# A change to a kernel

A Trainium2 kernel in raw Bass. Each change is traced through the code before it is run; then its result is given, and at the end why.

## The inputs

The reference program's inputs, by name, type and shape:

~~~text
L0_attn_x: float32 [32, 256, 128]
L0_attn_Wq: float32 [128, 128]
L0_attn_bq: float32 [128]
L0_attn_Wk: float32 [128, 128]
L0_attn_bk: float32 [128]
L0_attn_Wv: float32 [128, 128]
L0_attn_bv: float32 [128]
L0_attn_Wo: float32 [128, 128]
L0_attn_bo: float32 [128]
L0_ffn_gate_w: float32 [8, 128]
L0_ffn_gate_b: float32 [8]
L0_ffn_w1: float32 [8, 512, 128]
L0_ffn_b1: float32 [8, 512]
L0_ffn_w2: float32 [8, 128, 512]
L0_ffn_b2: float32 [8, 128]
L1_attn_W_qkv: float32 [128, 384]
L1_attn_b_qkv: float32 [384]
L1_attn_ln_w: float32 [128]
L1_attn_ln_b: float32 [128]
L1_ffn_shared_w1: float32 [512, 128]
L1_ffn_shared_w2: float32 [128, 512]
L1_ffn_experts_w1: float32 [8, 512, 128]
L1_ffn_experts_w2: float32 [8, 128, 512]
L1_ffn_gate_w: float32 [8, 128]
~~~

## The kernel

This version passes the check below. Parts that the changes do not touch are left out, as marked.

~~~python
import concourse.bass as bass
from concourse import mybir
from contextlib import ExitStack
F32 = mybir.dt.float32
BF16 = mybir.dt.bfloat16
U32 = mybir.dt.uint32
I32 = mybir.dt.int32
ALU = mybir.AluOpType
ACT = mybir.ActivationFunctionType
AX = mybir.AxisListType
P = 128
B, S, D = 32, 256, 128
T = B * S
TT = 512
# ... lines 15 to 20 left out
HID = 512
HC = HID // P
# ... lines 23 to 33 left out
RND = 8
NB0 = -(-(NS + E - 1) // RND) * RND
NB1 = -(-(TOPK * NS + E - 1) // RND) * RND
# ... lines 37 to 48 left out
def beyond(t, ahead, n):
    return isinstance(t, int) and t + ahead >= n
def started(t, k):
    return not isinstance(t, int) or t >= k
# ... lines 53 to 63 left out
        ins = dve.bn_stats(st[:, j, :], rows[:, j, :])
# ... lines 65 to 68 left out
        ins = dve.bn_aggr(mv[:, j, :], st[:, j, :])
    return ins
def inverse_deviation(pool, mv, rstd, eps, mhalf, added, count):
    pool.tensor_tensor(rstd, mv[:, :, 1], eps[:], ALU.add).then_inc(added, 1)
    pool.wait_ge(added, count + 1)
    return pool.tensor_tensor(rstd, rstd, mhalf[:], ALU.pow)
def layer_kernel(nc, x, Wq, bq, Wk, bk, Wv, bv, Wo, bo, gate0_w, gate0_b, w1_0, b1_0, w2_0, b2_0,
# ... lines 76 to 90 left out
    with ctx:
        def sb(name, shape, dt=F32, c=ctx):
            return c.enter_context(nc.sbuf_tensor(name, shape, dt))
        def pb(name, shape, c, dt=F32):
            return c.enter_context(nc.psum_tensor(name, shape, dt))
        def sem(name):
            return ctx.enter_context(nc.semaphore(name))
        settled = sem("settled")
        ident = sb("ident", [P, P])
# ... lines 100 to 121 left out
        eb0 = sb("eb0", [P, NB0 + RND], I32)
        eb1 = sb("eb1", [P, NB1 + RND], I32)
# ... lines 124 to 129 left out
        def routing_tiles(pre, stack, top):
            r = Routing()
            r.lg = sb(pre + "_lg", [P, SUB, E], F32, stack)
            r.oh = [sb(f"{pre}_oh{i}", [P, SUB, E], F32, stack) for i in range(top)]
            r.hit = sb(pre + "_hit", [P, SUB, E], F32, stack) if top > 1 else r.oh[0]
            r.lg2 = sb(pre + "_lg2", [P, SUB, E], F32, stack) if top > 1 else None
            r.m = [sb(f"{pre}_m{i}", [P, SUB], F32, stack) for i in range(top)]
            r.c = [sb(f"{pre}_c{i}", [P, SUB], F32, stack) for i in range(top)]
            r.rowf = sb(pre + "_rowf", [P, SUB], F32, stack)
            r.rk = sb(pre + "_rk", [P, SUB, E], F32, stack)
            r.pick = sb(pre + "_pick", [P, SUB, E], F32, stack)
            return r
        def first_of_largest(dve, link, lg, oh, m, c, n):
            link(dve.tensor_reduce(m, lg[:], AX.X, ALU.max))
            link(dve.tensor_tensor(oh[:], lg[:], m.unsqueeze(2).broadcast_to([P, n, E]), ALU.is_equal))
            link(dve.tensor_tensor(oh[:], oh[:], prio[:].unsqueeze(1).broadcast_to([P, n, E]), ALU.mult))
            link(dve.tensor_reduce(c[:], oh[:], AX.X, ALU.max))
            link(dve.tensor_tensor(oh[:], oh[:], c[:].unsqueeze(2).broadcast_to([P, n, E]), ALU.is_equal))
# ... lines 148 to 154 left out
        def assign_rows(dve, link, rt, pG, free, rows):
            for j in range(SUB):
                link(dve.tensor_copy(rt.rk[:, j, :], free[:]))
                link(dve.tensor_tensor(free[:], free[:], pG[:, 1, 0, j * E:(j + 1) * E], ALU.add))
            link(dve.tensor_tensor(rt.rk[:], rt.rk[:], pG[:, 0, 0, :].rearrange("p (n e) -> p n e", e=E), ALU.add))
            for oh, row in zip(rt.oh, rows):
                link(dve.tensor_tensor(rt.pick[:], oh[:], rt.rk[:], ALU.mult))
                link(dve.tensor_reduce(rt.rowf[:], rt.pick[:], AX.X, ALU.add))
                link(dve.tensor_copy(row, rt.rowf[:]))
        LINKS0 = 5 + 2 * SUB + 1 + 3
        with ExitStack() as ph:
# ... lines 166 to 177 left out
            pX = pb("pX", [P, TT], ph)
            pQ = pb("pQ", [P, TT], ph)
            pK = pb("pK", [P, TT], ph)
            pV = pb("pV", [P, SUB, D], ph)
            pL = pb("pL", [P, SUB, E], ph)
            pW = pb("pW", [P, 4, P], ph)
            pG = pb("pG", [P, 2, 2, SUB * E], ph)
# ... lines 185 to 212 left out
            def _(sp):
# ... lines 214 to 221 left out
                def store_norm(t, s):
                    sp.dma_start(xn0_d[:, bass.ds(t * SUB, SUB), :], xn[:, s, :, :]).then_inc(a_xnd[s], 16)
                def body(t, q):
# ... lines 225 to 227 left out
                    sp.dma_start(xt[:, q, :, :], x_v[:, bass.ds(t * SUB, SUB), :]).then_inc(a_x[q], 16)
# ... lines 229 to 235 left out
            def _(pool):
                pool.memset(ones[:], 1.0).then_inc(a_const, 1)
                pool.memset(ident[:], 0.0).then_inc(a_const, 1)
# ... lines 239 to 244 left out
                for m in (ident, identb):
# ... lines 246 to 277 left out
                def body(t, s):
                    third_part(t, s, 0)
                    third_part(t, s, 1)
                    if not beyond(t, 3, NT):
# ... lines 282 to 286 left out
            def _(dve):
# ... lines 288 to 299 left out
                def norm(t, q):
# ... lines 301 to 305 left out
                    dve.tensor_copy(xn[:, s, :, D:DR].bitcast(U32),
                                    dest0[:, bass.ds(t * SUB, SUB)].unsqueeze(2))
# ... lines 308 to 311 left out
                def body(t, q):
# ... lines 313 to 317 left out
                    if not beyond(t, 2, NT):
                        norm(t + 2, (q + 2) % 4)
                    dve.wait_ge(a_v, t + 1)
                    dve.tensor_tensor(V[:, bass.ds(t * SUB, SUB), :], pV[:],
                                      bv_bc[:].unsqueeze(1).broadcast_to([P, SUB, D]), ALU.add)
                    dve.tensor_tensor(rt.lg[:], pL[:],
                                      gb_bc[:].unsqueeze(1).broadcast_to([P, SUB, E]), ALU.add)\
# ... lines 325 to 331 left out
                    if not beyond(t, 3, NT):
                        statistics(t + 3, (q + 3) % 4)
                def assign(t):
                    dve.wait_ge(a_cnt, t + 1)
                    assign_rows(dve, chain(dve, a_route, LINKS0 * t + 5), rt, pG, rows0,
                                [row0[:, bass.ds(t * SUB, SUB)]])
# ... lines 338 to 346 left out
            def _(pe):
                pe.wait_ge(a_w, 16 * WLOADS)
                pe.wait_ge(a_const, 7 + E)
                for n in range(4):
                    ins = nc.tensor.transpose(pW[:, n, :], wload[:, n, :], ident[:])
                ins.then_inc(a_wT, 1)
                for n in range(2):
                    ins = nc.tensor.transpose(pG[:, 0, n, 0:E], gload[:, n, :], ident[0:E, 0:E])
                ins.then_inc(a_wT, 1)
                pe.wait_ge(a_wTs, 3)
                def transpose(t, s):
                    pe.wait_ge(a_xn, t + 1)
                    if started(t, 1):
                        pe.wait_ge(a_xT, t)
                    for j in range(SUB):
                        ins = nc.tensor.transpose(pX[:, j * P:(j + 1) * P], xn[:, s, j, 0:D], ident[:])
                    ins.then_inc(a_tr, 1)
# ... lines 364 to 385 left out
            def _(act):
                def copy_x(t, s):
                    act.wait_ge(a_tr, t + 1)
                    if started(t, 2):
                        act.wait_ge(a_v, t - 1)
                    act.copy(xnT[:, s, :], pX[:]).then_inc(a_xT, 1)
                act.wait_ge(a_w, 16 * WLOADS)
                def body(t, s):
                    if not is_last(t, NT):
                        copy_x(t + 1, 1 - s)
# ... lines 396 to 400 left out
                    for n, (ps, bias) in enumerate(((pQ, bqc), (pK, bkc))):
                        act.wait_ge(a_q, 2 * t + n + 1)
                        act.activation(qf[:, n, :], ps[:], ACT.Identity, bias=bias[:]).then_inc(a_qf, 1)
                        act.activation(parts[:, s, n, 0, :], ps[:], ACT.Identity, bias=bias[:])\
# ... lines 405 to 407 left out
                def store(t, s):
                    for n, dst in enumerate((qs_d, ks_d)):
                        act.wait_ge(a_low, 2 * t + n + 1)
                        act.wait_ge(a_mid, 2 * t + n + 1)
                        act.dma_start(dst[:, :, bass.ds(t * TT, TT)].rearrange("a d t -> d a t"),
                                      parts[:, s, n, :, :]).then_inc(a_pd[s], 16)
                copy_x(0, 0)
# ... lines 415 to 425 left out
        def blocks(pre, calls, free, start, xs, eb, bs, nb, ph):
            fill = sb(pre + "fill", [P, E + SPARE, DR], F32, ph)
            cnt = sb(pre + "cnt", [P, E], F32, ph)
            need = sb(pre + "need", [P, E, NS * TOPK], F32, ph)
            nblk = sb(pre + "nblk", [P, E], F32, ph)
            end = [sb(f"{pre}end{i}", [P, E], F32, ph) for i in range(2)]
            past = sb(pre + "past", [P, nb, E], F32, ph)
            mine = sb(pre + "mine", [P, nb, E], F32, ph)
            first = sb(pre + "first", [P, nb, E], F32, ph)
            ebf = sb(pre + "ebf", [P, nb], F32, ph)
            bsf = sb(pre + "bsf", [P, nb], F32, ph)
            lanes = sb(pre + "lanes", [P, 1], F32, ph)
            padf = sb(pre + "padf", [P, E], F32, ph)
            pad = sb(pre + "pad", [P, E], U32, ph)
            def pad_steps(pool):
# ... lines 441 to 449 left out
                for e in range(E):
                    pool.indirect_dma_start(
                        out=xs, out_offset=bass.IndirectOffsetOnAxis(pad[:, e:e + 1], 0),
                        in_=fill[:, e, :], in_offset=None).then_inc(r_dma, 16)
                pool.wait_ge(r_dma, 16 * (E + 1) * (calls + 1))
            def table_steps(dve):
                link = chain(dve, r_link, calls * BLOCK_LINKS)
                dve.wait_ge(r_lane, calls + 1)
                link(dve.tensor_scalar(padf[:], free[:], lanes[:], None, ALU.add))
                dve.tensor_copy(pad[:], padf[:]).then_inc(r_pad, 1)
                link(dve.tensor_tensor(cnt[:], free[:], region[:], ALU.subtract))
                link(dve.tensor_tensor(need[:], cnt[:].unsqueeze(2).broadcast_to([P, E, NS * TOPK]),
                                       thr[:], ALU.is_gt))
                link(dve.tensor_reduce(nblk[:], need[:], AX.X, ALU.add))
                link(dve.tensor_copy(end[0][:], nblk[:]))
                cur, step = 0, 1
                while step < E:
                    a, b = end[cur], end[1 - cur]
                    dve.tensor_copy(b[:, 0:step], a[:, 0:step])
                    link(dve.tensor_tensor(b[:, step:], a[:, step:], a[:, 0:E - step], ALU.add))
                    cur, step = 1 - cur, 2 * step
                last = end[cur]
                link(dve.tensor_tensor(past[:], blk[:, 0:nb, :],
                                       last[:].unsqueeze(1).broadcast_to([P, nb, E]), ALU.is_ge))
                link(dve.tensor_reduce(ebf[:], past[:], AX.X, ALU.add))
                dve.memset(eb[:, nb:], 0)
                link(dve.tensor_scalar(eb[:, 0:nb], ebf[:], float(E - 1), None, ALU.min))
                dve.tensor_scalar(mine[:, :, 0:1], past[:, :, 0:1], -1.0, 1.0, ALU.mult, ALU.add)
                link(dve.tensor_tensor(mine[:, :, 1:E], past[:, :, 0:E - 1], past[:, :, 1:E], ALU.subtract))
                link(dve.tensor_tensor(nblk[:], last[:], nblk[:], ALU.subtract))
                link(dve.tensor_tensor(first[:], blk[:, 0:nb, :],
                                       nblk[:].unsqueeze(1).broadcast_to([P, nb, E]), ALU.subtract))
                link(dve.tensor_scalar(first[:], first[:], float(P), None, ALU.mult))
                link(dve.tensor_tensor(first[:], first[:], region[:].unsqueeze(1).broadcast_to([P, nb, E]),
                                       ALU.add))
                link(dve.tensor_tensor(first[:], first[:], mine[:], ALU.mult))
                link(dve.tensor_reduce(bsf[:], first[:], AX.X, ALU.add))
                link(dve.tensor_tensor(ebf[:], blk[:, 0:nb, 0], last[:, E - 1:E].broadcast_to([P, nb]),
                                       ALU.subtract))
                link(dve.tensor_scalar(ebf[:], ebf[:], float(P), float(E * REG), ALU.mult, ALU.add))
                link(dve.tensor_tensor(ebf[:], ebf[:], past[:, :, E - 1], ALU.mult))
                link(dve.tensor_tensor(bs[:], bsf[:], ebf[:], ALU.add))
            return pad_steps, table_steps
        with ExitStack() as ph:
# ... lines 494 to 504 left out
            R = sb("R", [P, 2, P], F32, ph)
# ... lines 506 to 508 left out
            pA = pb("pA", [P, 2, BG, P], ph)
            pB = pb("pB", [P, 2, 2, BG, P], ph)
            pO = pb("pO", [P, NBG, P], ph)
# ... lines 512 to 536 left out
            def _(sp):
                def load(h, s):
                    for i in range(NPART):
                        for j in range(NPART):
                            r = (NPART * i + j) * DK
                            sp.dma_start(qk[r:r + DK, s, 0, :], qs_d[i, bass.ds(h * DK, DK), :])\
                              .then_inc(b_qk[s], 16)
                    for i in range(NPART):
                        r = NPART * i * DK
                        sp.dma_start(qk[r:r + NPART * DK, s, 1, :],
                                     ks_d[:, bass.ds(h * DK, DK), :]).then_inc(b_qk[s], 16)
                def store(h, w, qh):
                    sp.wait_ge(b_oev, w + 1)
                    settle(sp, settled)
                    for c in range(BG):
                        sp.dma_start(oT_v[bass.ds(h, 1), :, :, c, qh, :].squeeze(0),
                                     Oev[32 * c:32 * c + DK, qh, :, :]).then_inc(b_od[qh], 16)
                def body(h, s):
# ... lines 555 to 557 left out
                    sp.dma_start(xr[:, s, :, :], xn0_d[:, bass.ds(h * SUB, SUB), :]).then_inc(b_xr[s], 16)
# ... lines 559 to 571 left out
            def _(pe):
# ... lines 573 to 582 left out
                def s2_group(n, u, s, j, g):
# ... lines 584 to 586 left out
                    for k in range(2):
                        for i, m in enumerate((mh, ml)):
                            nc.tensor.matmul(pB[:, g % 2, k, :, :], identb[:],
                                             m[:, j % 2, :].unsqueeze(1).broadcast_to([P, BG, P]),
# ... lines 591 to 646 left out
            def _(dve):
# ... lines 648 to 662 left out
                def part_sum(rows, g):
                    dve.tensor_reduce(Zg[:, :, g], rows.rearrange("p b q -> p q b"),
                                      AX.X, ALU.add).then_inc(b_part, 1)
# ... lines 666 to 674 left out
                def unit_sum(u, j):
# ... lines 676 to 678 left out
                    dve.tensor_reduce(Z[:], Zg[:], AX.X, ALU.add).then_inc(b_sum, 1)
# ... lines 680 to 683 left out
                def body(h, s):
                    if started(h, 2):
                        dve.wait_ge(b_sc[s], 32 * (h - s))
                    dve.tensor_copy(idx[:, s, :], row0[:, bass.ds(h * SUB, SUB)]).then_inc(b_idx, 1)
# ... lines 688 to 712 left out
            def _(act):
                def evac(h, qh):
# ... lines 715 to 718 left out
                    act.copy(Oev[:, qh, :, :], pO[:]).then_inc(b_oev, 1)
                def body(h, s):
                    if started(h, 2):
                        act.wait_ge(b_pv, 4 * (h - 1))
                    act.copy(Vh[:, s, :, :], V[:, :, bass.ds(h * DK, DK)]).then_inc(b_vh, 1)
# ... lines 724 to 739 left out
            def _(pool):
                def add_pairs(u, j):
# ... lines 742 to 744 left out
                    pool.tensor_tensor(pairs[:], Ex[:, j, 0:PAIRS, :], Ex[:, j, PAIRS:2 * PAIRS, :],
                                       ALU.add).then_inc(b_pair, 1)
                def body(h, s):
                    for j in range(4):
# ... lines 749 to 752 left out
                        pool.tensor_tensor(Ex[:, j, :, :], Ex[:, j, :, :],
                                           R[:, j % 2, :].unsqueeze(1).broadcast_to([P, B, P]),
# ... lines 755 to 759 left out
                        pool.indirect_dma_start(
                            out=xs0_d, out_offset=bass.IndirectOffsetOnAxis(idx[:, s, j:j + 1], 0),
# ... lines 762 to 767 left out
        w1T = sb("w1T", [P, 2 * E + 1, HID])
        w2T = sb("w2T", [P, 2 * E + 1, HC, D])
        b1c = sb("b1c", [P, E * HC])
# ... lines 771 to 778 left out
        with ExitStack() as ph:
            bo_bc = sb("bo_bc", [P, D], F32, ph)
            w1l = sb("w1l", [P, 4, HC, D], F32, ph)
            w2l = sb("w2l", [P, 4, HID], F32, ph)
            p1 = pb("p1", [P, 2, HID], ph)
            p2 = pb("p2", [P, 2, HC, D], ph)
            b1l = sb("b1l", [E * HC, P], F32, ph)
            pB1 = pb("pB1", [P, E * HC], ph)
            c_w = [sem(f"c_w{i}") for i in range(4)]
            c_b1 = sem("c_b1")
            c_b1T = sem("c_b1T")
            c_s = sem("c_s")
            c_tr = sem("c_tr")
            c_ev1 = sem("c_ev1")
            c_ev2 = sem("c_ev2")
            c_m = sem("c_m")
            SMALL = 8
            block = ph.enter_context(nc.Block())
            pad_steps, table_steps = blocks("r0", 0, rows0, T, xs0_d, eb0, bs0, NB0, ph)
            def groups(eng, one):
                for e in range(E):
                    one(e, e % 4, w1_0, w2_0, e)
                with eng.Fori(0, E // 4) as i:
                    for j in range(4):
                        one(E + 4 * i + j, j, w1_1, w2_1, 4 * i + j)
                one(2 * E, 0, None, None, 0)
            @block.sync
            def _(sp):
                sp.dma_start(b1l[:], b1_0.rearrange("e (c p) -> (e c) p", p=P)).then_inc(c_b1, 16)
                def one(k, s, w1, w2, e):
                    if started(k, 4):
                        sp.wait_ge(c_tr, k - 3)
                    a = sh_w1 if w1 is None else w1[e, :, :]
                    b = sh_w2 if w2 is None else w2[e, :, :]
                    sp.dma_start(w1l[:, s, :, :], a.rearrange("(c p) d -> p c d", p=P)).then_inc(c_w[s], 16)
                    sp.dma_start(w2l[:, s, :], b).then_inc(c_w[s], 16)
                groups(sp, one)
            @block.tensor
            def _(pe):
                def one(k, s, w1, w2, e):
                    pe.wait_ge(c_w[s], 8 * (k - s) + 32)
                    if started(k, 2):
                        pe.wait_ge(c_ev1, k - 1)
                        pe.wait_ge(c_ev2, k - 1)
                    for c in range(HC):
                        nc.tensor.transpose(p1[:, s % 2, c * P:(c + 1) * P], w1l[:, s, c, :], ident[:])
                        ins = nc.tensor.transpose(p2[:, s % 2, c, :], w2l[:, s, c * P:(c + 1) * P], ident[:])
                    ins.then_inc(c_tr, 1)
                groups(pe, one)
                pe.wait_ge(c_b1, 16)
                nc.tensor.transpose(pB1[:], b1l[:], ident[0:E * HC, 0:E * HC]).then_inc(c_b1T, 1)
            @block.scalar
            def _(act):
                act.dma_start(b2x[:], b2_0.partition_broadcast(P)).then_inc(c_s, 16)
                act.dma_start(bo_bc[:], bo.partition_broadcast(P)).then_inc(c_s, 16)
                act.dma_start(wqkv[:], W_qkv).then_inc(c_s, 16)
                act.dma_start(bqk1[:, 0:1], b_qkv[0:D].rearrange("(p a) -> p a", a=1)).then_inc(c_s, 16)
                act.dma_start(bqk1[:, 1:2], b_qkv[D:2 * D].rearrange("(p a) -> p a", a=1)).then_inc(c_s, 16)
                act.dma_start(bv1[:], b_qkv[2 * D:3 * D].partition_broadcast(P)).then_inc(c_s, 16)
                act.dma_start(lnw[:], ln_w.partition_broadcast(P)).then_inc(c_s, 16)
                act.dma_start(lnb[:], ln_b.partition_broadcast(P)).then_inc(c_s, 16)
                def one(k, s, w1, w2, e):
                    act.wait_ge(c_tr, k + 1)
                    act.copy(w1T[:, bass.ds(k, 1), :], p1[:, s % 2, :].unsqueeze(1)).then_inc(c_ev1, 1)
                groups(act, one)
                act.wait_ge(c_b1T, 1)
                act.copy(b1c[:], pB1[:])
            @block.vector
            def _(dve):
                table_steps(dve)
                def one(k, s, w1, w2, e):
                    dve.wait_ge(c_tr, k + 1)
                    dve.tensor_copy(w2T[:, bass.ds(k, 1), :, :], p2[:, s % 2, :, :].unsqueeze(1)).then_inc(c_ev2, 1)
                groups(dve, one)
                dve.wait_ge(c_s, 16 * SMALL)
                dve.tensor_tensor(b2x[:], b2x[:], bo_bc[:].unsqueeze(1).broadcast_to([P, E, D]), ALU.add)
            @block.gpsimd
            def _(pool):
                pad_steps(pool)
                link = chain(pool, c_m, 0)
                link(pool.memset(mdiag[:], 1.0))
                link(pool.memset(mcross[:], 1.0))
                link(pool.affine_select(out=mdiag[:], in_=mdiag[:], compare_op=ALU.is_ge, fill=0.0, base=0,
                                        pattern=[[1, P]], channel_multiplier=-1))
                link(pool.affine_select(out=mdiag[:], in_=mdiag[:], compare_op=ALU.is_ge, fill=0.0,
                                        base=SPAN - 1, pattern=[[-1, P]], channel_multiplier=1))
                link(pool.affine_select(out=mcross[:], in_=mcross[:], compare_op=ALU.is_ge, fill=0.0,
                                        base=SPAN - 1 - P, pattern=[[-1, P]], channel_multiplier=1))
        e_x = [sem(f"e_x{i}") for i in range(RND)]
# ... lines 868 to 876 stand in the diff
        def experts(pre, layer, xs, y, eb, bs, nb, k0):
# ... lines 878 to 889 stand in the diff
                block = ph.enter_context(nc.Block())
                loads = [0]
                def experts_of(eng, k):
                    loads[0] += 1
                    regs = [eng.alloc_register(f"{pre}e{loads[0]}_{j}") for j in range(RND + 2)]
                    eng.load(regs, eb[0:1, bass.ds(k, RND + 2)])
                    return [eng.snap(reg, donate=True, min_val=0, max_val=E - 1) for reg in regs]
                @block.sync
                def _(sp):
                    def body(k, q):
                        first = sp.value_load(bs[0:1, bass.ds(k, 1)], min_val=0, max_val=E * REG + (SPARE - 1) * P)
                        if started(k, RND):
                            sp.wait_ge(e_st[q], 16 // RND * (k0 + k - q))
                            settle(sp, settled)
                        sp.dma_start(xb[:, q, :], xs[bass.ds(first, P), :]).then_inc(e_x[q], 16)
                    sweep(sp, nb, body, RND)
                @block.gpsimd
                def _(pool):
                    def body(k, q):
                        pool.wait_ge(e_yb, k0 + k + 1)
                        settle(pool, settled)
                        pool.indirect_dma_start(
                            out=y, out_offset=bass.IndirectOffsetOnAxis(xb[:, q, D:DR].bitcast(U32), 0),
                            in_=yb[:, q, :], in_offset=None).then_inc(e_st[q], 16)
                    sweep(pool, nb, body, RND)
                    for q in range(RND):
                        pool.wait_ge(e_st[q], 16 // RND * (k0 + nb))
                @block.tensor
                def _(pe):
                    def transpose_x(k, q):
                        pe.wait_ge(e_x[q], 16 // RND * (k0 + k - q) + 16)
# ... lines 921 to 942 stand in the diff
                            ins = nc.tensor.matmul(pY[q % 2][:].unsqueeze(1), hT[:, q % 2, c, :],
                                                   w2L[:, bass.ds(e, 1), c, :],
                                                   start=(c == 0), stop=(c == HC - 1))
                        ins.then_inc(e_y, 1)
                    def body(k, q):
# ... lines 948 to 966 stand in the diff
                    def copy_x(k, q):
                        act.wait_ge(e_xp, k0 + k + 1)
# ... lines 969 to 1007 stand in the diff
                            dve.wait_ge(e_st[q], 16 // RND * (k0 + k - q))
                        if layer == 0:
                            ins = dve.tensor_tensor(yb[:, q, :].unsqueeze(1), pY[q % 2][:].unsqueeze(1),
                                                    b2x[:, bass.ds(e, 1), :], ALU.add)
                        else:
# ... lines 1013 to 1025 stand in the diff
            rt = routing_tiles("d", ph, TOPK)
            idx = sb("d_idx", [P, 4, TOPK, SUB], U32, ph)
            oT = sb("d_oT", [P, 2, TT], F32, ph)
            ye = sb("d_ye", [P, 2, SUB, D], F32, ph)
            acc = sb("d_acc", [P, 4, SUB, D], F32, ph)
            xn = sb("d_xn", [P, 4, TOPK, SUB, DR], F32, ph)
            xnT = sb("d_xnT", [P, 2, TT], F32, ph)
            st = sb("d_st", [P, SUB, 6], F32, ph)
            mv = sb("d_mv", [P, SUB, 2], F32, ph)
            rs = sb("d_rs", [P, SUB], F32, ph)
            st2 = sb("d_st2", [P, SUB, 6], F32, ph)
            mv2 = sb("d_mv2", [P, SUB, 2], F32, ph)
            rs2 = sb("d_rs2", [P, SUB], F32, ph)
            qkT = sb("d_qkT", [P, 2, TT], F32, ph)
            v = sb("d_v", [P, SUB, D], F32, ph)
            sm = sb("d_sm", [P, 2, 3, P], F32, ph)
            o = sb("d_o", [P, SUB, D], F32, ph)
            hT = sb("d_hT", [P, HC, TT], F32, ph)
            pC = pb("d_pC", [P, SUB, D], ph)
            pL = pb("d_pL", [P, SUB, E], ph)
            pH = pb("d_pH", [P, 2, TT], ph)
            pM = pb("d_pM", [P, 2, TT], ph)
            pG = pM[:, 1, 3 * P:4 * P].rearrange("p (a b n) -> p a b n", a=2, b=2)
            pV = pb("d_pV", [P, SUB, D], ph)
            pY = pb("d_pY", [P, SUB, D], ph)
            d_x = [sem(f"d_x{i}") for i in range(4)]
            d_agg = sem("d_agg")
            d_agg2 = sem("d_agg2")
            d_st2 = sem("d_st2s")
            d_copy = sem("d_copy")
            d_hit = sem("d_hit")
            d_cnt = sem("d_cnt")
            d_route = sem("d_route")
            d_sc = [sem(f"d_sc{i}") for i in range(4)]
            d_wo = sem("d_wo")
            d_sum = sem("d_sum")
            d_x1 = sem("d_x1s")
            d_st = sem("d_sts")
            d_ve = sem("d_ve")
            d_rs = sem("d_rss")
            d_xn = sem("d_xns")
            d_tr = sem("d_tr")
            d_xT = sem("d_xTs")
            d_lg = sem("d_lg")
            d_lgs = sem("d_lgs")
            d_up = sem("d_up")
            d_h = sem("d_h")
            d_y = sem("d_y")
            d_qk = sem("d_qk")
            d_qks = sem("d_qks")
            d_v = sem("d_vp")
            d_vs = sem("d_vs")
            d_s = sem("d_s")
            d_sm = sem("d_sms")
            d_o = sem("d_op")
            d_os = sem("d_os")
            d_ve2 = sem("d_ve2")
            d_rs2 = sem("d_rs2s")
            d_ln = sem("d_ln")
            d_ys = sem("d_ys")
            d_acc = sem("d_accs")
            d_x2 = [sem(f"d_x2{i}") for i in range(4)]
            WS = 2 * E
            LINKS = 3
            LINKS1 = 2 * 5 + 3 + 2 * SUB + 1 + 3 * TOPK
            block = ph.enter_context(nc.Block())
            @block.sync
            def _(sp):
                def store(t, q):
                    sp.wait_ge(d_acc, t + 1)
                    settle(sp, settled)
                    sp.dma_start(x2_d[:, bass.ds(t * SUB, SUB), :], acc[:, q, :, :]).then_inc(d_x2[q], 16)
                def body(t, q):
                    if started(t, 4):
                        sp.wait_ge(d_x2[q], 4 * (t - q))
                        settle(sp, settled)
                    if started(t, 2):
                        sp.wait_ge(d_wo, t - 1)
                        settle(sp, settled)
                        sp.wait_ge(d_sum, t - 1)
                        settle(sp, settled)
                    sp.dma_start(oT[:, q % 2, :], oT_d[:, bass.ds(t * TT, TT)]).then_inc(d_x[q], 16)
                    sp.dma_start(ye[:, q % 2, :, :], y0_v[:, bass.ds(t * SUB, SUB), :]).then_inc(d_x[q], 16)
                    sp.dma_start(acc[:, q, :, :], x_v[:, bass.ds(t * SUB, SUB), :]).then_inc(d_x[q], 16)
# ... lines 1110 to 1117 left out
            def _(pe):
# ... lines 1119 to 1127 left out
                def transpose(t, q):
                    pe.wait_ge(d_xn, t + 1)
                    for j in range(SUB):
                        ins = nc.tensor.transpose(pC[:, j, :], xn[:, q, 0, j, 0:D], ident[:])
                    ins.then_inc(d_tr, 1)
# ... lines 1133 to 1140 left out
                def up(t, s, c):
                    if c >= 2:
                        pe.wait_ge(d_h, HC * t + c - 1)
                    elif started(t, 1):
                        pe.wait_ge(d_h, HC * t)
                    nc.tensor.matmul(pH[:, c % 2, :], w1T[:, WS, c * P:(c + 1) * P], xnT[:, s, :],
                                     start=True, stop=True).then_inc(d_up, 1)
                def body(t, q):
# ... lines 1149 to 1151 left out
                    up(t, s, 0)
                    up(t, s, 1)
# ... lines 1154 to 1159 left out
                    up(t, s, 2)
                    up(t, s, 3)
# ... lines 1162 to 1175 left out
                    pe.wait_ge(d_h, HC * (t + 1))
                    if started(t, 1):
                        pe.wait_ge(d_ys, t)
                    for j in range(SUB):
                        for c in range(HC):
                            ins = nc.tensor.matmul(pY[:, j, :], hT[:, c, j * P:(j + 1) * P],
                                                   w2T[:, WS, c, :], start=(c == 0), stop=(c == HC - 1))
# ... lines 1183 to 1202 left out
            def _(act):
                def copy_xT(t, q):
# ... lines 1205 to 1209 left out
                    act.copy(xnT[:, s, :], pC[:].rearrange("p j n -> p (j n)")).then_inc(d_xT, 1)
                    act.copy(xn[:, q, 1, :, 0:D], xn[:, q, 0, :, 0:D]).then_inc(d_copy, 1)
                def silu(t, c):
                    if started(t, 1) and c == 0:
                        act.wait_ge(d_y, t)
                    act.wait_ge(d_up, HC * t + c + 1)
                    act.activation(hT[:, c, :], pH[:, c % 2, :], ACT.Silu).then_inc(d_h, 1)
                def body(t, q):
# ... lines 1218 to 1221 left out
                    for i in range(2):
                        act.wait_ge(d_qk, 2 * t + i + 1)
                        act.activation(qkT[:, i, :], pM[:, i, :], ACT.Identity,
                                       bias=bqk1[:, i:i + 1]).then_inc(d_qks, 1)
# ... lines 1226 to 1232 left out
            def _(dve):
                def first_sum(t, q):
                    s = q % 2
                    dve.wait_ge(d_x[q], 12 * (t - q) + 48)
                    dve.tensor_tensor(acc[:, q, :, :], acc[:, q, :, :], ye[:, s, :, :], ALU.add).then_inc(d_sum, 1)
                    dve.wait_ge(d_wo, t + 1)
                    dve.wait_ge(d_sum, t + 1)
                    dve.tensor_tensor(acc[:, q, :, :], pC[:], acc[:, q, :, :], ALU.add).then_inc(d_x1, 1)
                    dve.wait_ge(d_x1, t + 1)
                    row_statistics(dve, st[:], mv[:], acc[:, q, :, :], d_st, t, settled).then_inc(d_agg, 1)
                def norm(t, q):
# ... lines 1244 to 1246 left out
                    for i in range(TOPK):
                        dve.tensor_copy(xn[:, q, i, :, D:DR].bitcast(U32),
                                        dest1[:, i, bass.ds(t * SUB, SUB)].unsqueeze(2))
# ... lines 1250 to 1253 left out
                def choose(t):
# ... lines 1255 to 1260 left out
                    link(dve.tensor_tensor(rt.lg2[:], rt.lg2[:], rt.lg[:], ALU.add))
                    first_of_largest(dve, link, rt.lg2, rt.oh[1], rt.m[1][:], rt.c[1], SUB)
                    link(dve.tensor_tensor(rt.hit[:], rt.oh[0][:], rt.oh[1][:], ALU.add))
                    dve.sem_inc(d_hit, 1)
                    for i in range(TOPK):
                        dve.tensor_copy(top1[:, i, bass.ds(t * SUB, SUB)], rt.m[i][:])
# ... lines 1267 to 1270 left out
                def finish(t, q):
# ... lines 1272 to 1277 left out
                    link(dve.tensor_tensor(o[:], o[:], lnw[:].unsqueeze(1).broadcast_to([P, SUB, D]), ALU.mult))
                    link(dve.tensor_tensor(o[:], o[:], lnb[:].unsqueeze(1).broadcast_to([P, SUB, D]), ALU.add))
                    dve.wait_ge(d_ys, t + 1)
                    dve.tensor_tensor(acc[:, q, :, :], acc[:, q, :, :], o[:], ALU.add).then_inc(d_acc, 1)
                def body(t, q):
# ... lines 1283 to 1291 left out
                    dve.tensor_tensor(v[:], pV[:], bv1[:].unsqueeze(1).broadcast_to([P, SUB, D]),
                                      ALU.add).then_inc(d_vs, 1)
                    for b in range(2):
                        dve.wait_ge(d_s, 2 * t + b + 1)
                        sc = pM[:, b, :].rearrange("p (n q) -> p n q", q=P)
                        dve.scalar_tensor_tensor(
                            sm[:, b, 0:2, :], sc[:, 0:2, :], SCALE1,
                            mdiag[:].unsqueeze(1).broadcast_to([P, 2, P]),
# ... lines 1300 to 1305 left out
                    dve.tensor_tensor(acc[:, q, :, :], pY[:], acc[:, q, :, :], ALU.add).then_inc(d_ys, 1)
# ... lines 1307 to 1318 left out
            def _(pool):
# ... lines 1320 to 1322 left out
                def scatter(t, q):
# ... lines 1324 to 1326 left out
                    for i in range(TOPK):
                        for j in range(SUB):
                            pool.indirect_dma_start(
                                out=xs1_d, out_offset=bass.IndirectOffsetOnAxis(idx[:, q, i, j:j + 1], 0),
# ... lines 1331 to 1353 left out
        with ExitStack() as ph:
# ... lines 1355 to 1368 left out
            def _(sp):
                def body(t, s):
# ... lines 1371 to 1373 left out
                    sp.dma_start(acc[:, s, :, :], x2_d[:, bass.ds(t * SUB, SUB), :]).then_inc(f_x[s], 16)
                    sp.dma_start(ye[:, s, :, :, :], y1_v[:, bass.ds(t * SUB, SUB), :, :]).then_inc(f_x[s], 16)
                sweep(sp, NT, body, 4)
            @block.vector
            def _(dve):
                def gates_of(t, s):
                    if started(t, 4):
                        dve.wait_ge(f_2, t - 3)
                    for i in range(TOPK):
                        ins = dve.tensor_copy(gt[:, s, i, :], gate[:, i, bass.ds(t * SUB, SUB)])
                    ins.then_inc(f_i, 1)
                def body(t, s):
                    dve.wait_ge(f_i, t + 1)
                    dve.wait_ge(f_x[s], 8 * (t - s) + 32)
                    for i, done in enumerate((f_1, f_2)):
                        for j in range(SUB):
                            ins = dve.scalar_tensor_tensor(acc[:, s, j, :], ye[:, s, j, i, :],
                                                           gt[:, s, i, j:j + 1], acc[:, s, j, :],
                                                           ALU.mult, ALU.add)
# ... lines 1393 to 1395 left out
                    if not beyond(t, 2, NT):
# ... lines 1397 to 1400 left out
                link(dve.tensor_scalar(gate[:, 1, :], low[:], 1.0, None, ALU.add))
# ... lines 1402 to 1407 left out
            def _(act):
                def body(t, s):
                    act.wait_ge(f_2, t + 1)
                    act.dma_start(out_v[:, bass.ds(t * SUB, SUB), :], acc[:, s, :, :]).then_inc(f_out[s], 16)
# ... lines 1412 to 1436 left out
~~~

## The check

Each version is built for the chip and then run in the instruction-level simulator with its race detector on. The run must end, and the outputs must be finite and agree with the reference within bounds. A version can fail by a data race, a semaphore race, a deadlock, NaN or inf, wrong values, a read of memory that it has not written, or a refusal by the build. The simulator fills memory that was never written with NaN and refuses most reads of bytes that still belong to an earlier tile.

## Change 1, to the kernel above

~~~diff
--- before.py
+++ after.py
@@ -868,9 +868,9 @@
         e_xp = sem("e_xp")
         e_xT = sem("e_xT")
         e_u = sem("e_u")
-        e_hb = sem("e_hb")
-        e_hp = sem("e_hp")
-        e_hT = sem("e_hT")
+        e_w = sem("e_w")
+        e_ha = sem("e_ha")
+        e_hd = sem("e_hd")
         e_y = sem("e_y")
         e_yb = sem("e_yb")
         e_st = [sem(f"e_st{i}") for i in range(RND)]
@@ -878,12 +878,11 @@
             with ExitStack() as ph:
                 xb = sb(pre + "xb", [P, RND, DR], F32, ph)
                 xT = sb(pre + "xT", [P, 2, P], F32, ph)
-                hb = sb(pre + "hb", [P, 2, HID], F32, ph)
+                w1s = sb(pre + "w1s", [P, 2, HID], F32, ph)
                 hT = sb(pre + "hT", [P, 2, HC, P], F32, ph)
                 yb = sb(pre + "yb", [P, RND, D], F32, ph)
                 pX = [pb(f"{pre}pX{i}", [P, P], ph) for i in range(2)]
-                pU = [pb(f"{pre}pU{i}", [P, HID], ph) for i in range(2)]
-                pT = [pb(f"{pre}pT{i}", [P, HC, P], ph) for i in range(2)]
+                pU = [pb(f"{pre}pU{i}", [P, HC, P], ph) for i in range(2)]
                 pY = [pb(f"{pre}pY{i}", [P, D], ph) for i in range(2)]
                 w1L = w1T[:, layer * E:(layer + 1) * E, :]
                 w2L = w2T[:, layer * E:(layer + 1) * E, :, :]
@@ -921,22 +920,21 @@
                         if started(k, 2):
                             pe.wait_ge(e_xT, k0 + k - 1)
                         nc.tensor.transpose(pX[q % 2][:], xb[:, q, 0:D], ident[:]).then_inc(e_xp, 1)
-                    def up(k, q, e):
+                    def up(k, q):
                         pe.wait_ge(e_xT, k0 + k + 1)
+                        pe.wait_ge(e_w, k0 + k + 1)
                         if started(k, 2):
-                            pe.wait_ge(e_hb, k0 + k - 1)
-                        nc.tensor.matmul(pU[q % 2][:].unsqueeze(1), xT[:, q % 2, :], w1L[:, bass.ds(e, 1), :],
-                                         start=True, stop=True).then_inc(e_u, 1)
-                    def transpose_h(k, q):
-                        pe.wait_ge(e_hb, k0 + k + 1)
-                        if started(k, 2):
-                            pe.wait_ge(e_hT, k0 + k - 1)
+                            pe.wait_ge(e_ha, k0 + k - 1)
+                            if layer == 0:
+                                pe.wait_ge(e_hd, k - 1)
                         for c in range(HC):
-                            ins = nc.tensor.transpose(pT[q % 2][:, c, :], hb[:, q % 2, c * P:(c + 1) * P],
-                                                      ident[:])
-                        ins.then_inc(e_hp, 1)
+                            ins = nc.tensor.matmul(pU[q % 2][:, c, :], w1s[:, q % 2, c * P:(c + 1) * P],
+                                                   xT[:, q % 2, :], start=True, stop=True)
+                        ins.then_inc(e_u, 1)
                     def down(k, q, e):
-                        pe.wait_ge(e_hT, k0 + k + 1)
+                        pe.wait_ge(e_ha, k0 + k + 1)
+                        if layer == 0:
+                            pe.wait_ge(e_hd, k + 1)
                         if started(k, 2):
                             pe.wait_ge(e_yb, k0 + k - 1)
                         for c in range(HC):
@@ -948,19 +946,14 @@
                         if q == 0:
                             es[:] = experts_of(pe, k)
                         if not beyond(k, 2, nb):
-                            up(k + 2, (q + 2) % RND, es[q + 2])
-                        if not beyond(k, 3, nb):
-                            transpose_x(k + 3, (q + 3) % RND)
+                            transpose_x(k + 2, (q + 2) % RND)
                         if not beyond(k, 1, nb):
-                            transpose_h(k + 1, (q + 1) % RND)
+                            up(k + 1, (q + 1) % RND)
                         down(k, q, es[q])
-                    es = experts_of(pe, 0)
+                    es = [None] * (RND + 2)
                     transpose_x(0, 0)
                     transpose_x(1, 1)
-                    up(0, 0, es[0])
-                    transpose_x(2, 2)
-                    up(1, 1, es[1])
-                    transpose_h(0, 0)
+                    up(0, 0)
                     sweep(pe, nb, body, RND)
                 @block.scalar
                 def _(act):
@@ -969,39 +962,43 @@
                         if started(k, 2):
                             act.wait_ge(e_u, k0 + k - 1)
                         act.copy(xT[:, q % 2, :], pX[q % 2][:]).then_inc(e_xT, 1)
-                    def leave_up(k, q):
+                    def leave_up(k, q, e):
                         act.wait_ge(e_u, k0 + k + 1)
                         if started(k, 2):
-                            act.wait_ge(e_hp, k0 + k - 1)
+                            act.wait_ge(e_y, k0 + k - 1)
                         if layer == 0:
-                            ins = act.copy(hb[:, q % 2, :], pU[q % 2][:])
+                            for c in range(HC // 2):
+                                ins = act.activation(hT[:, q % 2, c, :], pU[q % 2][:, c, :], ACT.Relu,
+                                                     bias=b1c[:, bass.ds(e * HC + c, 1)])
                         else:
-                            ins = act.activation(hb[:, q % 2, :], pU[q % 2][:], ACT.Silu)
-                        ins.then_inc(e_hb, 1)
+                            ins = act.activation(hT[:, q % 2, :, :], pU[q % 2][:], ACT.Silu)
+                        ins.then_inc(e_ha, 1)
                     def body(k, q):
+                        if layer == 0 and q == 0:
+                            es[:] = experts_of(act, k)
                         if not beyond(k, 2, nb):
-                            leave_up(k + 2, (q + 2) % RND)
-                        if not beyond(k, 3, nb):
-                            copy_x(k + 3, (q + 3) % RND)
+                            copy_x(k + 2, (q + 2) % RND)
+                        if not beyond(k, 1, nb):
+                            leave_up(k + 1, (q + 1) % RND, es[q + 1])
+                    es = [None] * (RND + 2) if layer == 1 else experts_of(act, 0)
                     copy_x(0, 0)
                     copy_x(1, 1)
-                    leave_up(0, 0)
-                    copy_x(2, 2)
-                    leave_up(1, 1)
+                    leave_up(0, 0, es[0])
                     sweep(act, nb, body, RND)
                 @block.vector
                 def _(dve):
-                    def leave_h(k, q, e):
-                        dve.wait_ge(e_hp, k0 + k + 1)
+                    def stage_w(k, q, e):
+                        if started(k, 2):
+                            dve.wait_ge(e_u, k0 + k - 1)
+                        dve.tensor_copy(w1s[:, q % 2, :].unsqueeze(1), w1L[:, bass.ds(e, 1), :]).then_inc(e_w, 1)
+                    def leave_up(k, q, e):
+                        dve.wait_ge(e_u, k0 + k + 1)
                         if started(k, 2):
                             dve.wait_ge(e_y, k0 + k - 1)
-                        if layer == 0:
-                            for c in range(HC):
-                                ins = dve.tensor_scalar(hT[:, q % 2, c, :], pT[q % 2][:, c, :],
-                                                        b1c[:, bass.ds(e * HC + c, 1)], 0.0, ALU.add, ALU.max)
-                        else:
-                            ins = dve.tensor_copy(hT[:, q % 2, :, :], pT[q % 2][:])
-                        ins.then_inc(e_hT, 1)
+                        for c in range(HC // 2, HC):
+                            ins = dve.tensor_scalar(hT[:, q % 2, c, :], pU[q % 2][:, c, :],
+                                                    b1c[:, bass.ds(e * HC + c, 1)], 0.0, ALU.add, ALU.max)
+                        ins.then_inc(e_hd, 1)
                     def finish(k, q, e):
                         dve.wait_ge(e_y, k0 + k + 1)
                         if started(k, RND):
@@ -1013,13 +1010,18 @@
                             ins = dve.tensor_copy(yb[:, q, :], pY[q % 2][:])
                         ins.then_inc(e_yb, 1)
                     def body(k, q):
-                        if layer == 0 and q == 0:
+                        if q == 0:
                             es[:] = experts_of(dve, k)
-                        if not beyond(k, 1, nb):
-                            leave_h(k + 1, (q + 1) % RND, es[q + 1])
+                        if layer == 0 and not beyond(k, 1, nb):
+                            leave_up(k + 1, (q + 1) % RND, es[q + 1])
+                        if not beyond(k, 2, nb):
+                            stage_w(k + 2, (q + 2) % RND, es[q + 2])
                         finish(k, q, es[q])
-                    es = [None] * (RND + 1) if layer == 1 else experts_of(dve, 0)
-                    leave_h(0, 0, es[0])
+                    es = experts_of(dve, 0)
+                    stage_w(0, 0, es[0])
+                    stage_w(1, 1, es[1])
+                    if layer == 0:
+                        leave_up(0, 0, es[0])
                     sweep(dve, nb, body, RND)
         experts("x0", 0, xs0_d, y0_d, eb0, bs0, NB0, 0)
         with ExitStack() as ph:
~~~

### Trace

**1. The hunks.**
- Semaphores: `e_hb`, `e_hp`, `e_hT` give way to `e_w`, `e_ha`, `e_hd`.
- Tiles: `hb` is replaced by `w1s` [P, 2, HID]; `pT` goes; `pU[i]` becomes [P, HC, P].
- PE: `up` is now four matmuls with `w1s` stationary and `xT` moving; `transpose_h` goes; `down` waits on `e_ha` and, in layer 0, `e_hd`.
- PE body and prologue: transpose at k+2, `up` at k+1, `down` at k; `es` starts as None.
- ACT: `leave_up` writes `hT` from `pU`, chunks 0 and 1 with Relu and a `b1c` bias in layer 0, all chunks with Silu in layer 1; `experts_of(act, …)` is new.
- DVE: new `stage_w` copies `w1L[e]` into `w1s`; `leave_up` reads `pU` chunks 2 and 3 in layer 0.
- DVE body and prologue: experts are loaded in both layers; `leave_up(k+1)`, `stage_w(k+2)`, `finish(k)`.

**2. Shapes and space.** HC = 512 // 128 = 4. `pU[i]` holds 4 × 128 × 4 = 2048 bytes per partition, one whole bank. `w1s` has the same size as `hb`, and PSUM use drops by two banks, so space is no issue.

**3. Values.** `matmul(pU[..][:, c, :], w1s[:, q % 2, c*P:(c+1)*P], xT[:, q % 2, :])` gives lhsT.T @ rhs. The lhsT is [d, 128 hidden] and the rhs is [d, 128 tokens], so the output is [hidden, tokens]. That is the layout `down` expects in `hT[:, q % 2, c, :]`, and the per-partition bias `b1c[:, e*HC + c]` matches it. Relu(x + b) equals the `add` then `max 0.0` of the DVE half. Each matmul has `start=True, stop=True` on its own columns and nothing accumulates, so clearing the written-bits loses no sum.

**4. First writes.** `w1s` slot 0 is written by `stage_w(0, 0, es[0])`, which raises `e_w` to k0+1, and `up(0, 0)` waits `e_w >= k0 + 1`. `stage_w` runs for k = 0, 1, then k+2 up to nb−1, which is nb increments in either layer, so the k0 offset fits. `e_ha` also counts nb per layer. `e_hd` is raised in layer 0 only, is waited on without k0, and k0 is 0 there. On PE, `es` is filled at q == 0 before `down(k, q, es[q])` uses it. The call for layer 1 is left out.

**5. Slot reuse.**
- `w1s[q % 2]`: `stage_w(k)` waits `e_u >= k0 + k - 1`, the end of `up(k-2)`. For k = 2 that is `e_u >= 1`, which is `up(0)`.
- `xT`: `copy_x` has the same wait on `e_u`.
- `pU[q % 2]`: `up(k)` waits `e_ha >= k0 + k - 1` and `e_hd >= k - 1`, covering both readers of block k−2.
- `hT`: both `leave_up` versions wait `e_y >= k0 + k - 1`, which is `down(k-2)`.
- `down(k)` waits for both halves, `e_ha >= k0 + k + 1` and `e_hd >= k + 1`.

All the SBUF slots are closed by these lines, and so is PE's write against the readers of `pU`.

**6. Progress.** The PE order is tx0, tx1, up0, then tx2, up1, down0, then tx3, up2, down1.
- tx2 needs `e_xT >= 1`, given by ACT's first copy.
- up1 needs `e_xT >= 2` and `e_w >= 2`, both from the prologues.
- ACT trip 0 runs `copy_x(2)`, needing `e_xp >= 3` and `e_u >= 1`, then `leave_up(1)`, needing `e_u >= 2`.
- DVE trip 0 runs `leave_up(1)` (`e_u >= 2`), `stage_w(2)` (`e_u >= 1`) and `finish(0)` (`e_y >= 1`).
- Trip 1: up2 needs `e_w >= 3`, staged in DVE trip 0. `leave_up(2)` needs `e_u >= 3` and `e_y >= 1`, both earlier in PE order. down1 has no `e_yb` wait yet; down2 needs `e_yb >= 1` from `finish(0)`.
- Middle trip k = 10: up11 needs `e_w >= 12`, from `stage_w(11)` in DVE trip 9, which needed only `e_u >= 10`.
- Last trip: the `beyond` guards drop the look-ahead calls, and `down(nb-1)` finds `e_ha` and `e_hd` at nb. The body of `sweep` is left out.

No cycle of waits appears.

**7. Operands.** `es[q + 2]` reaches index 9 of RND + 2 = 10 registers, and `eb` has nb + RND columns. At k = nb − 8 the load ends at column nb + 1, inside the tensor, whose tail `dve.memset(eb[:, nb:], 0)` fills. The dynamic slice moves from PE's moving operand to a DVE copy source, SBUF to SBUF in fp32, which is legal. ACT's bias is now a [P, 1] SBUF pointer at a register offset. The Trainium skill does not say whether that offset is allowed there, so a refusal stays possible but is not shown. `b1c` was written by `act.copy(b1c[:], pB1[:])` in the earlier block.

**8. The two readers of `pU` in layer 0.** Do ACT and DVE touch one bank at once?
- ACT: `act.wait_ge(e_u, k0 + k + 1)`, then reads `pU[q % 2][:, c, :]` for c = 0, 1, bytes 0 to 1023.
- DVE: `dve.wait_ge(e_u, k0 + k + 1)`, then reads `pU[q % 2][:, c, :]` for c = 2, 3, bytes 1024 to 2047.
- By step 2 these ranges lie in the same 2 KiB bank, on all 128 partitions, so all four quadrants are shared.
- ACT never waits on `e_hd`, and DVE never waits on `e_ha`. The only other wait in the two `leave_up` calls is the shared `e_y`.
- At k = 0 both prologue calls are released by the same increment, `e_u` reaching 1. ACT has finished its two `copy_x` calls or is close to it, and DVE has finished both stagings.
- No indirect chain orders them either. The only path from `e_ha` to DVE runs through PE's `down(k)` or `up(k+2)`, which come after both reads.

The Trainium skill ("PSUM — Partial Sum Buffer") states that two engines on one bank and quadrant collide even when both only read and even on disjoint columns, and that guarding goes by bank and quadrant rather than by address. Before the change each of `pU` and `pT` had a single reader. In layer 1 ACT alone reads `pU`, so the fault belongs to layer 0, from block 0 onward.

**9. Neighbours and removed waits.** The two DVE `tensor_scalar` calls and the two ACT activations write disjoint chunks of `hT`, with the increment on the last instruction of each group. The removed waits on `e_hb`, `e_hp` and `e_hT` guarded `hb` and `pT`, which are gone, or `pU` and `hT`, which step 5 shows covered again. Each new semaphore has one incrementing engine, so every wait value has one meaning.

**10. Weighing.** Values, counts and progress hold. A build refusal of the register-offset bias is possible but rests on nothing printed. The unordered ScalarE and VectorE reads of one `pU` bank exist on every schedule, first at block 0 of `experts("x0", 0, …)`. The forecast is a PSUM bank conflict reported as a data race.

Verdict before the run: it fails with a data race (chance of passing: 17 in 100).

### Result

The version failed with a data race.

~~~text
PsumBankConflict: PSUM bank conflict (core 0): DVE READ(x0pU0) and the earlier Activation READ(x0pU0) both use PSUM bank 2, partitions 0-31, and nothing orders them: the earlier instruction is Activation instruction #445 and engine DVE is only synchronized with Activation instructions through #443.
Prior Instruction I-9539 : ACT Activation out=[dt.float32@x0hT_set:[[1024, 128], [1, 128]]] in=[dt.float32@x0pU0_set:[[512, 128], [1, 128]], dt.float32@b1c_set:R[Activation_tmp_9537][[32, 128], [1, 1]], 1, 0] func=ActivationFunctionType.Relu 
Current Instruction I-10034 : DVE TensorScalarPtr out=[dt.float32@x0hT_set+256:[[1024, 128], [1, 128]]] in=[dt.float32@x0pU0_set+256:[[512, 128], [1, 128]], dt.float32@b1c_set:R[DVE_tmp_10041][[32, 128], [1, 1]], 0] op0=AluOpType.add reverse0=False op1=AluOpType.max reverse1=False apply_transpose=False is_tensor_scalar_addr=False is_scalar_tensor_tensor=False is_tensor_tensor_scan=False negate_second_output=False 
~~~

## Trying a fix

Step 8 found it: the DVE read starting at element 256 of `x0pU0` and Activation #445 share bank 2, while DVE is synchronized only through #443. DVE's half must wait for `e_ha`, raised by the second Relu. Layer 1 needs nothing: ACT alone reads `pU` there.

~~~diff
--- before.py
+++ after.py
@@ -994,4 +994,5 @@
                     def leave_up(k, q, e):
                         dve.wait_ge(e_u, k0 + k + 1)
+                        dve.wait_ge(e_ha, k0 + k + 1)
                         if started(k, 2):
                             dve.wait_ge(e_y, k0 + k - 1)
~~~

`e_ha` at k0 + k + 1 means that both Relu reads of block k are done, so DVE's reads follow them. ACT's block k needs `e_u` and `down(k-2)`, whose `e_hd` count DVE raised in its earlier `leave_up(k-2)`, so no cycle forms. ACT's reads of block k+2 follow `up(k+2)`, which waits for `e_hd`. No tile or count changes. The remaining risk is a second fault that the stop at block 0 hid. Chance of passing: 88 in 100.

The patched version passed the check.

The run confirms that one wait on `e_ha` in VectorE's `leave_up` orders the two readers, and the check finds no second fault behind the first; the patched version was not run on a chip. It cures the fault and keeps the change, but gives up the overlap of the two halves' reads within a block. Giving each half its own bank would be another place to mend. "The stop at block 0" is only likely: the message names the tensor `x0pU0`, not the block.

## Why change 1 failed

The rule comes from the message and from the Trainium skill ("PSUM — Partial Sum Buffer"), which agree: two engines on one bank and quadrant must be ordered, even for two reads of disjoint columns. Before the change ScalarE alone read `pU`. By that page a chip raises `PSUM_COLLISION` and colliding readers mostly get wrong data when the reads overlap in time (not run here).

The trace in hindsight. The forecast before the first run was right. Step 8 decided it, using the 2048-byte count of step 2. Two side remarks overstate, without changing a conclusion. Step 8 says VectorE has finished both stagings when `e_u` reaches 1, but `up(0, 0)` waits only for `e_w >= k0 + 1`, the first staging; the second merely precedes `leave_up(0, 0, es[0])` in VectorE's queue. Step 6 says `stage_w(11)` needed only `e_u >= 10`, but in layer 0 it stands behind `leave_up(10)`, which waits for `e_u >= 11` and `e_y >= 9`; PE raises both before `up(11)`, so no cycle follows. The doubt of steps 7 and 10 about a register-offset bias on ScalarE is settled for the build: the Relu in the message carries `b1c_set:R[Activation_tmp_9537]` and was executed in the simulator, which says nothing about the chip. Step 4 rested on the left-out layer-1 call for k0, and step 6 on the left-out `sweep`. The patched version keeps all the waits of the change and adds one, and its pass supports steps 4 to 6.

To carry over. When a change splits the evacuation of one PSUM tile between ScalarE and VectorE, compute the byte range each engine reads and check whether both fall in one 2 KiB bank on shared quadrants. If they do, a common wait on the producer does not order them; they need separate banks, separate quadrants, or a wait, chain of waits or barrier that orders one reader after the other. The same holds for any two engines that touch one bank and quadrant, whether they read or write.
